# A change to a kernel

A Trainium2 kernel in raw Bass. Each change is traced through the code before it is run; then its result is given, and at the end why.

## The inputs

The reference program's inputs, by name, type and shape:

~~~text
x: float32 [128, 64, 128]
ctx_1024: float32 [128, 64, 128]
L0_ffn_gate_w: float32 [8, 128]
L0_ffn_w1: float32 [8, 128, 128]
L0_ffn_b1: float32 [8, 128]
L0_ffn_w2: float32 [8, 128, 128]
L0_ffn_b2: float32 [8, 128]
L0_ffn_w3: float32 [8, 128, 128]
L0_ffn_b3: float32 [8, 128]
L0_ffn_sw1: float32 [256, 128]
L0_ffn_sw2: float32 [256, 128]
L0_ffn_sw3: float32 [128, 256]
L1_xattn_Wq: float32 [128, 128]
L1_xattn_bq: float32 [128]
L1_xattn_qk_b: float32 [128]
L1_xattn_Wv: float32 [128, 128]
L1_xattn_bv: float32 [128]
L1_ffn_clip_x: float32 [1]
L1_ffn_clip_down: float32 [1]
L1_ffn_w_gate: float32 [352, 128]
L1_ffn_w_up: float32 [352, 128]
L1_ffn_w_down: float32 [128, 352]
~~~

## The kernel

This version passes the check below. Parts that the changes do not touch are left out, as marked.

~~~python
from contextlib import ExitStack
import concourse.bass as bass
from concourse import mybir
fp32 = mybir.dt.float32
fp32r = mybir.dt.float32r
bf16 = mybir.dt.bfloat16
i32 = mybir.dt.int32
ALU = mybir.AluOpType
ACT = mybir.ActivationFunctionType
AX = mybir.AxisListType
RMAX = bass.bass_isa.ReduceOp.max
P = 128
TOK = 8192
SEQ = 64
CH = 512
TPC = CH // P
NCH = TOK // CH
NT = TOK // P
EARLY = NT - 2 * TPC
E = 8
NB_FFN = 3
I_FFN = 352
EPS = 1e-5
QMAX = 127.0
MAGIC = 12582912.0
SPLIT = (0, 1, 2, 3, 4, 5, 6, 7)
WHOLE = tuple(e for e in range(E) if e not in SPLIT)
W1, W3, SW1, SW2, W2 = 0, 8, 16, 18, 20
NW = W2 + len(SPLIT)
SW3, W2_WHOLE = 0, 2
NF = W2_WHOLE + len(WHOLE)
SCORE_SCALE = (P / 16) ** -0.5
def build(nc, x, ctxT, wall, wfull, biases, b3rep, b3pick, gateT, wqT, wvT, wgu, wd, clips, ident, causal, down8, out):
    x_v = x.rearrange("(t p) d -> p t d", p=P)
    out_v = out.rearrange("(t p) d -> p t d", p=P)
    weight_dram = nc.dram_tensor("weight_by_tile", (NT * E, P), fp32).ap()
    mask_dram = nc.dram_tensor("mask_by_tile", (NT * E, P), bf16).ap()
    with ExitStack() as ctx:
        def sb(name, shape, dt=fp32):
            return ctx.enter_context(nc.sbuf_tensor(name, shape, dt))
        def sem(name):
            return ctx.enter_context(nc.semaphore(name))
        def tile4(ap):
            return ap.rearrange("p (t n) -> p t n", t=TPC)
        X = sb("X", [P, TOK])
# ... lines 46 to 87 left out
        HT = NT // 2
        GW = HT * E
# ... lines 90 to 118 left out
        magic_t = sb("magic_t", [P, 1])
        clip = sb("clip", [P, 2])
        table_out = sb("table_out", [P, 1])
        sig = sb("sig", [P, 2])
        stat = sb("stat", [P, 2, TPC, 6])
        mv_now = sb("mv_now", [P, 2, TPC, 2])
# ... lines 125 to 140 left out
        bank = [ctx.enter_context(nc.psum_tensor(f"bank{i}", [P, CH], fp32)) for i in range(8)]
# ... lines 142 to 157 left out
        LOADS = [(0, 1), (1, 1), (2, 1), (3, 1), (4, 4), (8, 8)]
        x_dma = [sem(f"x_dma{i}") for i in range(len(LOADS))]
        c_dma = [sem(f"c_dma{i}") for i in range(len(LOADS))]
        names = """consts weights_dma small_dma landed tables pool_consts act_consts
            amax_done wscale_done wgu_rounded wd_rounded diag_done wprep_pe wprep_done bqk_done b3_step b3_ready
            stat1_done stats1 sqrt1 recip1 xn_done base_done ctx_copied s_done sm_done o_done x1_done stat2_done stats2
            sqrt2 recip2 n2_done t2_done n2_copied n2_stored logits_done wh_done wl_done
            route shifted exp_g expclip routed route_t tr_copied
            weight_stored mask_stored
            wb_dma0 wb_dma1 mk_dma nh_done nl_done xs_done xh_done xl_done p1_done p3_done p2_done
# ... lines 168 to 174 left out
        S = {n: sem(n) for n in names}
        def has(c, lag=0):
            return not isinstance(c, int) or 0 <= c - lag < NCH
        def skewed(engine, slot, lag):
            for c in range(lag):
                slot(c)
            with engine.Fori(lag, NCH) as c:
                slot(c)
            for c in range(NCH, NCH + lag):
                slot(c)
        def paired(engine, slot, lag, head=8, peeled=0, first=0):
            for c in range(first, head):
                slot(c, c % 2)
            with engine.Fori(head // 2, (NCH - peeled) // 2) as j:
                slot(2 * j, 0)
                slot(2 * j + 1, 1)
            for c in range(NCH - peeled, NCH + lag):
                slot(c, c % 2)
        def wait(engine, name, value):
            if not isinstance(value, int) or value > 0:
                engine.wait_ge(S[name], value)
        block = ctx.enter_context(nc.Block())
        @block.sync
        def _(sp):
            def load(i):
                c0, n = LOADS[i]
                sp.dma_start(X[:, c0 * CH:(c0 + n) * CH].rearrange("p (t d) -> p t d", d=P),
                             x_v[:, c0 * TPC:(c0 + n) * TPC, :]).then_inc(x_dma[i], 16)
                if i >= 2:
                    sp.dma_start(ctx_t[:, c0 * CH:(c0 + n) * CH], ctxT[:, c0 * CH:(c0 + n) * CH]).then_inc(c_dma[i], 16)
            def arrived(i):
                sp.wait_ge(x_dma[i], 16)
                sp.wait_ge(c_dma[i], 16)
                sp.sem_inc(S["landed"], LOADS[i][1])
# ... lines 209 to 219 left out
            arrived(3)
            small = ((bias[:, :], biases), (d8[:, :], down8), (b3a, b3rep), (pick[:, :], b3pick), (clip[:, :], clips.partition_broadcast(P)))
            for dst, src in small:
                sp.dma_start(dst, src).then_inc(S["small_dma"], 16)
            sp.dma_start(wstage, wall[:, 0:W2, :]).then_inc(S["weights_dma"], 16)
            sp.dma_start(w2stage, wall[:, W2:NW, :]).then_inc(S["weights_dma"], 16)
# ... lines 226 to 228 left out
            def store_routes(half):
                sp.wait_ge(S["tr_copied"], half + 1)
                rows = slice(half * GW, (half + 1) * GW)
                for dram, tr, stored in ((weight_dram, g_tr, "weight_stored"), (mask_dram, g_mtr, "mask_stored")):
                    sp.dma_start(dram[rows, :].rearrange("(g p) k -> p g k", p=P), tr.rearrange("p (g k) -> p g k", k=P))\
                        .then_inc(S[stored], 16)
                sp.wait_ge(S["weight_stored"], 16 * (half + 1))
                sp.wait_ge(S["mask_stored"], 16 * (half + 1))
# ... lines 237 to 239 left out
            def broadcast(c, half):
                src = w_v[bass.ds(c, 1), :, half * 512:half * 512 + 512]
                src = src.rearrange("c t n -> (c t) n").partition_broadcast(P)
                sp.dma_start(wb[:, half, :, :], src).then_inc(S[f"wb_dma{half}"], 16)
            def masks(c):
                for part in range(3):
                    dst = mk[part * E:(part + 1) * E, bass.ds((c % 2) * CH, CH)].rearrange("e (t k) -> e t k", t=TPC)
                    src = k_v[bass.ds(c, 1), :, :, :].rearrange("c e t k -> (c e) t k")
                    sp.dma_start(dst, src).then_inc(S["mk_dma"], 16)
# ... lines 249 to 257 left out
            def hold(name, value):
                sp.wait_ge(S[name], value)
                sp.sem_inc(S["sp_held"], 1)
            def next_chunk(c):
                hold("xs_done", E * c - 4)
                broadcast(c, 0)
                hold("xs_done", E * c)
                broadcast(c, 1)
# ... lines 266 to 283 left out
        def _(pe):
# ... lines 285 to 288 left out
            def stage_a(c, p):
# ... lines 290 to 304 left out
                if has(c, 5):
                    wait(pe, "n2_done", c - 4)
                    wait(pe, "n2_stored", c - 6)
                    for t in range(TPC):
                        cols = slice(t * P, (t + 1) * P)
                        last = nc.tensor.transpose(t2_bank[1 - p][:, cols], n2[:, 1 - p, cols], id32[:, :])
                    last.then_inc(S["t2_done"], 1)
                if has(c, 6):
                    wait(pe, "n2_copied", c - 5)
                    for t in range(TPC):
                        half = 1 if isinstance(c, int) and c - 6 >= NCH // 2 else 0
                        col = ((c - 6 - half * NCH // 2) * TPC + t) * E
                        last = mm(logits_bank[half][:, bass.ds(col, E)], n2_now[:, p, t * P:(t + 1) * P],
                                  gate_w[:, :], start=True, stop=True)
                    last.then_inc(S["logits_done"], 1)
                if isinstance(c, int) and c == 18:
                    transpose_routes(0)
            def transpose_routes(half):
                pe.wait_ge(S["routed"], half + 1)
                for g in range(2):
                    cols = slice(g * P, (g + 1) * P)
                    nc.tensor.transpose(tr_bank[half][:, cols], g_a[:, cols], id32[:, :])
                    last = nc.tensor.transpose(mtr_bank[half][:, cols], g_mask[:, cols], id16[:, :])
                last.then_inc(S["route_t"], 1)
            paired(pe, stage_a, 6, peeled=2)
            def mm3(out, w, hi, lo, start=True, stop=True):
                mm(out, wh[:, w, :], hi, start=start, stop=False)
                mm(out, wh[:, w, :], lo, start=False, stop=False)
                return mm(out, wl[:, w, :], hi, start=False, stop=stop)
            def shared_block(c, i):
                mm3(bank[6][:, :], SW1 + i, nh[:, :], nl[:, :])
                mm3(bank[7][:, :], SW2 + i, nh[:, :], nl[:, :]).then_inc(S["ab_done"], 1)
            def stage_b(c, e):
                n = E * c + e
                here = has(c)
                if here and e == 0:
                    wait(pe, "nh_done", c + 1)
                    wait(pe, "nl_done", c + 1)
                    wait(pe, "zz_done", c)
                    wait(pe, "x2_done", c)
                    wait(pe, "mk_dma", 48 * (c + 1))
                    if isinstance(c, int) and c == 1:
                        wait(pe, "tr_copied", 2)
                    shared_block(c, 0)
                if here:
                    wait(pe, "xh_done", n + 1)
                    wait(pe, "xl_done", n + 1)
                    wait(pe, "silu_done", n - 1)
                    if (e - 2) % E in SPLIT:
                        wait(pe, "hh_done", split_count(c if e >= 2 else c - 1, (e - 2) % E))
                    mm3(p1_bank[e % 2], W1 + e, xh[:, e % 4, :], xl[:, e % 4, :]).then_inc(S["p1_done"], 1)
                    wait(pe, "m3_done", n - 1)
                    mm3(p3_bank[e % 2], W3 + e, xh[:, e % 4, :], xl[:, e % 4, :], stop=False)
                    mm(p3_bank[e % 2], b3s[:, e, :], mk[:, bass.ds((c % 2) * CH, CH)], start=False, stop=True)\
                        .then_inc(S["p3_done"], 1)
                k = (e - 3) % E
                if step_exists(c, e, 3):
                    wait(pe, "prod_done", n - 4)
                    if k in SPLIT:
                        wait(pe, "hh_done", split_count(c if e >= 3 else c - 1, k))
                        wait(pe, "hl_done", split_count(c if e >= 3 else c - 1, k))
                        mm3(p2_bank[k % 2], W2 + SPLIT.index(k), hh[:, k % 4, :], hl[:, k % 2, :])\
                            .then_inc(S["p2_done"], 1)
                    else:
                        wait(pe, "silu_done", n - 2)
                        mm(p2_bank[k % 2], wf[:, W2_WHOLE + WHOLE.index(k), :], hid_b[:, k % 4, :], start=True, stop=True)\
                            .then_inc(S["p2_done"], 1)
                if here and e == 2:
                    wait(pe, "ga_done", 2 * c + 1)
                    wait(pe, "g_done", 2 * c + 1)
                    shared_block(c, 1)
                if isinstance(c, int) and (c, e) == (0, 6):
                    wait(pe, "g_done", 2)
                    transpose_routes(1)
                if here and e == 5:
                    wait(pe, "g_done", 2 * c + 2)
                    wait(pe, "ga_done", 2 * c + 2)
                    for i in range(2):
                        last = mm(bank[6][:, :], wf[:, SW3 + i, :], gg[:, i, :], start=i == 0, stop=i == 1)
                    last.then_inc(S["z_done"], 1)
                if isinstance(c, int) and (c, e) == (NCH, 4):
                    wait(pe, "c_weights", 32)
                    wait(pe, "m3_done", E * NCH)
                    wait(pe, "prod_done", E * NCH)
                    stage_c(0, 0)
                if e == 6 and has(c, 1):
                    wait(pe, "acc_done", E * c)
                    wait(pe, "g_done", 2 * c + 2 if here else 2 * NCH)
                    for t in range(TPC):
                        cols = slice(t * P, (t + 1) * P)
                        last = nc.tensor.transpose(bank[7][:, cols], yf[:, cols], id32[:, :])
                    last.then_inc(S["yt_done"], 1)
            pe.wait_ge(S["wh_done"], 1)
            pe.wait_ge(S["wl_done"], 2)
            pe.wait_ge(S["b3_ready"], 1)
            pe.wait_ge(S["shifted"], 2)
            pe.wait_ge(S["tr_copied"], 1)
            def stage_c(c, p):
                if has(c):
                    wait(pe, "n3_done", c + 1)
                    wait(pe, "n3t_done", c)
                    for t in range(TPC):
                        cols = slice(t * P, (t + 1) * P)
                        last = nc.tensor.transpose(bank[0][:, cols], n3[:, p, cols], id32[:, :])
                    last.then_inc(S["t3_done"], 1)
                    wait(pe, "vt_done", c)
                    mm(bank[1][:, :], wv[:, :], ctx_t[:, bass.ts(c, CH)], start=True, stop=True).then_inc(S["vt_pe"], 1)
                if has(c, 2):
                    wait(pe, "probs_done", c - 1)
                    wait(pe, "pt_done", c - 2)
                    for t in range(TPC):
                        last = nc.tensor.transpose(bank[4][:, t * P:(t + 1) * P], pr[p][:, t, :], id32[:, :])
                    last.then_inc(S["pt_pe"], 1)
                if has(c):
                    wait(pe, "n3t_done", c + 1)
                    wait(pe, "qt_done", c)
                    mm(bank[2][:, :], wq[:, :], n3_t[:, p, :], start=True, stop=True).then_inc(S["qt_pe"], 1)
                if has(c, 1):
                    wait(pe, "vt_done", c)
                    wait(pe, "v_done", c - 1)
                    for t in range(TPC):
                        cols = slice(t * P, (t + 1) * P)
                        last = nc.tensor.transpose(bank[3][:, cols], v_t[:, 1 - p, cols], id32[:, :])
                    last.then_inc(S["v_pe"], 1)
                if has(c, 2):
                    wait(pe, "pt_done", c - 1)
                    wait(pe, "v_done", c - 1)
                    wait(pe, "x3_done", c - 2)
                    for t in range(TPC):
                        cols = slice(t * P, (t + 1) * P)
                        last = mm(bank[6][:, cols], pr_t[:, p, cols], v_tok[:, p, cols], start=True, stop=True)
                    last.then_inc(S["o3_pe"], 1)
                if has(c):
                    wait(pe, "qt_done", c + 1)
                    wait(pe, "vt_done", c + 1)
                    wait(pe, "sub_done", c - 1)
                    if isinstance(c, int) and c == 1:
                        wait(pe, "x2_done", NCH + 1)
                    for t in range(TPC):
                        for half in range(2):
                            cols = slice(t * P + half * SEQ, t * P + half * SEQ + SEQ)
                            last = mm(sc_bank[p][half * SEQ:(half + 1) * SEQ, t * SEQ:(t + 1) * SEQ], q_t[:, p, cols],
                                      v_t[:, p, cols], start=True, stop=True)
                    last.then_inc(S["sc_pe"], 1)
            steps(pe, stage_b)
            paired(pe, stage_c, 2, head=4, first=1)
            pe.wait_ge(S["vt_done"], NCH)
            pe.wait_ge(S["qt_done"], NCH)
            pe.wait_ge(S["v_done"], NCH)
            pe.wait_ge(S["pr_zero"], 1)
            pe.wait_ge(S["wgu_rounded"], 1)
            for b in range(2 * NB_FFN):
                nc.tensor.transpose(wgu_pe[:, b * P:(b + 1) * P], wgu_q[:, b * P:(b + 1) * P], id16[:, :])
            pe.wait_ge(S["wd_rounded"], 1)
            for b in range(NB_FFN):
                nc.tensor.transpose(wd_pe[:, b * P:(b + 1) * P], wd_q[:, b * P:(b + 1) * P], id16[:, :])
            pe.wait_ge(S["diag_done"], 1)
            mm(down_pe, ones[:, :], wd_diag, start=True, stop=True).then_inc(S["wprep_pe"], 1)
            def stage_d1(c, p):
                if has(c, 2):
                    wait(pe, "xq_done", c - 1)
                    for i, b in enumerate((2, 0, 1)):
                        if b == 2:
                            wait(pe, "up_done", c - 2)
                        else:
                            wait(pe, "h_done", 2 * (c - 3) + i)
                        for k in (b, NB_FFN + b):
                            last = mm(bank[1 + k][:, :], wgq[:, k * P:(k + 1) * P], xq[:, p, :], start=True, stop=True)
                        last.then_inc(S["gu_done"], 1)
                if has(c, 1):
                    wait(pe, "qn_done", c)
                    wait(pe, "xq_done", c - 2)
                    for t in range(TPC):
                        cols = slice(t * P, (t + 1) * P)
                        last = nc.tensor.transpose(t4_bank[1 - p][:, cols], qn[:, 1 - p, cols], id16[:, :])
                    last.then_inc(S["t4_done"], 1)
            pe.wait_ge(S["wprep_done"], 1)
            paired(pe, stage_d1, 2, head=4)
            def stage_d2(c, p):
                wait(pe, "hq_dve", c + 1)
                wait(pe, "hq_act", c + 1)
                wait(pe, "scaled_done", c - 1)
                for t in range(TPC):
                    for b in range(NB_FFN):
                        last = mm(down_bank[p][:, t * P:(t + 1) * P], hq[:, p, b * CH + t * P:b * CH + (t + 1) * P],
                                  wdq[:, b * P:(b + 1) * P], start=b == 0, stop=b == NB_FFN - 1)
                last.then_inc(S["down_done"], 1)
            paired(pe, stage_d2, 0, head=2)
        @block.scalar
        def _(act):
            A = nc.scalar.activation
            for i in range(2):
                cols = slice(LOADS[i][0] * CH, (LOADS[i][0] + LOADS[i][1]) * CH)
                act.dma_start(ctx_t[:, cols], ctxT[:, cols]).then_inc(c_dma[i], 16)
            act.wait_ge(S["act_consts"], 1)
            def load_table(function):
                A(table_out[:, :], eps_t[:, :], function).then_inc(S["tables"], 1)
            load_table(ACT.Sqrt)
            def stage_a(c, p):
                if has(c, 1):
                    wait(act, "aggr1_done", c)
                    wait(act, "recip1", c - 2)
                    A(sd_a[:, 0, 1 - p, :], mv_a[:, 0, 1 - p, :, 1], ACT.Sqrt, bias=eps_t[:, :]).then_inc(S["sqrt1"], 1)
                if has(c):
                    wait(act, "landed", c + 1)
                    wait(act, "s_done", c - 1)
                    A(ctx_now[:, p, :], ctx_t[:, bass.ts(c, CH)], ACT.Copy).then_inc(S["ctx_copied"], 1)
                if has(c, 4):
                    wait(act, "aggr2_done", c - 3)
                    wait(act, "recip2", c - 5)
                    A(sd_a[:, 1, p, :], mv_a[:, 1, p, :, 1], ACT.Sqrt, bias=eps_t[:, :]).then_inc(S["sqrt2"], 1)
                if has(c, 6):
                    wait(act, "t2_done", c - 5)
                    wait(act, "logits_done", c - 7)
                    A(n2_now[:, p, :], t2_bank[p], ACT.Copy).then_inc(S["n2_copied"], 1)
                    A(n2_t[:, bass.ts(c - 6, CH)], t2_bank[p], ACT.Copy).then_inc(S["n2_stored"], 1)
                if has(c, 1):
                    wait(act, "nb1_done", c)
                    wait(act, "o_done", c - 2)
                    wait(act, "base_done", c - 2)
                    for t in range(TPC):
                        last = A(xn[:, 1 - p, t * P:(t + 1) * P], X[:, bass.ds(((c - 1) * TPC + t) * P, P)], ACT.Identity,
                                 scale=rs_a[:, 0, 1 - p, t:t + 1], bias=nb_a[:, 1 - p, t:t + 1])
                    last.then_inc(S["xn_done"], 1)
                if isinstance(c, int) and c == 14:
                    route_exp(0)
                if isinstance(c, int) and c in (16, 17):
                    act.wait_ge(S["weights_dma"], 48)
                    if c == 16:
                        A(wh[:, W2:NW, :], w2stage, ACT.Copy)
                    else:
                        A(wh[:, 0:W2, :], wstage, ACT.Copy).then_inc(S["wh_done"], 1)
                if isinstance(c, int) and c == 18:
                    copy_routes(0)
            def split_high(c):
                A(nh[:, :], n2_t[:, bass.ts(c, CH)], ACT.Copy).then_inc(S["nh_done"], 1)
            def route_exp(half):
                act.wait_ge(S["shifted"], half + 1)
                A(g_sc, g_a, ACT.Exp).then_inc(S["exp_g"], 1)
            def copy_routes(half):
                act.wait_ge(S["route_t"], half + 1)
                A(g_tr, tr_bank[half], ACT.Copy)
                A(g_mtr, mtr_bank[half], ACT.Copy).then_inc(S["tr_copied"], 1)
            paired(act, stage_a, 6, peeled=2)
            split_high(0)
            route_exp(1)
            act.wait_ge(S["small_dma"], 80)
            A(sig[:, :], clip[:, :], ACT.Exp, scale=-1.0).then_inc(S["expclip"], 1)
            load_table(ACT.Silu)
            def stage_b(c, e):
                n = E * c + e
                here = has(c)
                if isinstance(c, int) and (c, e) == (1, 1):
                    copy_routes(1)
                if here and e in (3, 6):
                    i = e // 3 - 1
                    wait(act, "ab_done", 2 * c + i + 1)
                    wait(act, "g_done", 2 * c + i)
                    A(ga, bank[6][:, :], ACT.Silu).then_inc(S["ga_done"], 1)
                if e == 1 and has(c, 1):
                    wait(act, "z_done", c)
                    wait(act, "zz_added", c - 1)
                    A(zz, bank[6][:, :], ACT.Copy).then_inc(S["zz_done"], 1)
                k = (e - 3) % E
                if step_exists(c, e, 3):
                    wait(act, "p1_done", n - 2)
                    wait(act, "hl_done", n - 4)
                    A(hid_b[:, k % 2, :], p1_bank[k % 2], ACT.Silu, bias=bias[:, k:k + 1]).then_inc(S["silu_done"], 1)
                    if k in SPLIT:
                        wait(act, "p2_done", n - 6)
                        A(hh[:, k % 4, :], p1_bank[k % 2], ACT.Silu, bias=bias[:, k:k + 1]).then_inc(S["hh_done"], 1)
                if here:
                    wait(act, "xs_done", n + 1)
                    wait(act, "p3_done", n - 3)
                    A(xh[:, e % 4, :], xs[:, e % 2, :], ACT.Copy).then_inc(S["xh_done"], 1)
                if step_exists(c, e, 3):
                    wait(act, "p3_done", n - 2)
                    wait(act, "prod_done", n - 6)
                    A(m3[:, k % 4, :], p3_bank[k % 2], ACT.Copy).then_inc(S["m3_done"], 1)
                if isinstance(c, int) and (c, e) == (NCH, 3):
                    sqrt3(0)
                if e == 6 and chunk_follows(c):
                    wait(act, "ab_done", 2 * (c + 1))
                    split_high(c + 1)
            def sqrt3(part):
                tiles = slice(0, EARLY) if part == 0 else slice(EARLY, NT)
                act.wait_ge(S["stats3"], NCH if part else NCH - 2)
                A(sd[2][:, tiles], mv[2][:, tiles, 1], ACT.Sqrt, bias=eps_t[:, :]).then_inc(S["sqrt3"], 1)
            steps(act, stage_b)
            act.wait_ge(S["bqk_done"], 1)
            act.wait_ge(S["pr_zero"], 1)
            def stage_c(c, p):
                if has(c):
                    wait(act, "t3_done", c + 1)
                    wait(act, "qt_pe", c - 1)
                    A(n3_t[:, p, :], bank[0][:, :], ACT.Copy).then_inc(S["n3t_done"], 1)
                    wait(act, "vt_pe", c + 1)
                    wait(act, "v_pe", c - 1)
                    wait(act, "sc_pe", c - 1)
                    A(v_t[:, p, :], bank[1][:, :], ACT.Identity, bias=bias[:, 18:19]).then_inc(S["vt_done"], 1)
                if has(c, 2):
                    wait(act, "pt_pe", c - 1)
                    wait(act, "o3_pe", c - 3)
                    A(pr_t[:, p, :], bank[4][:, :], ACT.Copy).then_inc(S["pt_done"], 1)
                if isinstance(c, int) and c == 1:
                    sqrt3(1)
                if has(c, 1):
                    wait(act, "sub_done", c)
                    wait(act, "pt_pe", c - 2)
                    for half in range(2):
                        rows = slice(half * SEQ, (half + 1) * SEQ)
                        A(pr[1 - p][rows, :, half * SEQ:(half + 1) * SEQ], sc[rows, 1 - p, :, :], ACT.Exp, scale=SCORE_SCALE)\
                            .then_inc(S["exp_done"], 1)
                if has(c):
                    wait(act, "qt_pe", c + 1)
                    A(q_t[:, p, :], bank[2][:, :], ACT.Identity, bias=bqk[:, :]).then_inc(S["qt_done"], 1)
                if has(c, 1):
                    wait(act, "v_pe", c)
                    wait(act, "o3_pe", c - 2)
                    A(v_tok[:, 1 - p, :], bank[3][:, :], ACT.Copy).then_inc(S["v_done"], 1)
            paired(act, stage_c, 2, head=4)
            for tiles, chunks in ((slice(0, EARLY), NCH - 2), (slice(EARLY, NT), NCH)):
                act.wait_ge(S["stats4"], chunks)
                A(sd[3][:, tiles], mv[3][:, tiles, 1], ACT.Sqrt, bias=eps_t[:, :]).then_inc(S["sqrt4"], 1)
            load_table(ACT.Silu)
            act.wait_ge(S["wprep_pe"], 1)
            A(wgq[:, :], wgu_pe, ACT.Copy)
            A(wdq[:, :], wd_pe, ACT.Copy)
            A(down_scale[:, :], down_pe, ACT.Copy).then_inc(S["wprep_done"], 1)
            act.wait_ge(S["step_done"], 1)
            def stage_d1(c, p):
                if has(c, 2):
                    for i, b in enumerate((2, 0, 1)):
                        wait(act, "gu_done", 3 * (c - 2) + i + 1)
                        if b == 2:
                            wait(act, "h2_done", c - 2)
                        else:
                            wait(act, "h_done", 2 * (c - 3) + i)
                        A(sg[:, b * CH:(b + 1) * CH], bank[1 + b][:, :], ACT.Silu, scale=wgu_i[:, b:b + 1])\
                            .then_inc(S["sg_done"], 1)
                        if b == 2:
                            A(up_2, bank[6][:, :], ACT.Identity, scale=wgu_i[:, 5:6]).then_inc(S["up_done"], 1)
                if has(c, 1):
                    wait(act, "t4_done", c)
                    wait(act, "gu_done", 3 * (c - 2))
                    A(xq[:, 1 - p, :], t4_bank[1 - p], ACT.Copy).then_inc(S["xq_done"], 1)
            paired(act, stage_d1, 2, head=4)
            act.wait_ge(S["qs_dve"], 2)
            def stage_d2(c, p):
                if has(c, 2):
                    wait(act, "hmagic_done", c - 1)
                    wait(act, "down_done", c - 3)
                    A(hq[:, p, 2 * CH:3 * CH], arena[:, bass.ds(((c - 2) * 3 + 2) * CH, CH)], ACT.Identity,
                      bias=minus_magic_t[:, :]).then_inc(S["hq_act"], 1)
                if has(c):
                    wait(act, "hclamp_done", c + 1)
                    hid = arena[:, bass.ds(c * 3 * CH, 3 * CH)]
                    A(hid, hid, ACT.Identity, scale=qs[:, 1, 3:4], bias=magic_t[:, :]).then_inc(S["hmagic_done"], 1)
            paired(act, stage_d2, 2, head=4)
        @block.vector
        def _(dve):
            V = nc.vector
# ... lines 667 to 683 left out
            def stats_rows(norm, c):
                for t in range(TPC):
                    last = V.bn_stats(stat[:, norm % 2, t, :], X[:, bass.ds((c * TPC + t) * P, P)])
                last.then_inc(S[f"stat{norm + 1}_done"], 1)
            def stats_aggregate(norm, c):
                dve.wait_ge(S[f"stat{norm + 1}_done"], c + 1)
                dve.sem_inc(S["dve_held"], 1)
                for t in range(TPC):
                    last = V.bn_aggr(mv_now[:, norm % 2, t, :], stat[:, norm % 2, t, :])
                last.then_inc(S[f"aggr{norm + 1}_done"], 1)
            def stats_keep(norm, c):
                dve.wait_ge(S[f"aggr{norm + 1}_done"], c + 1)
                V.tensor_copy(mv[norm][:, bass.ds(c * TPC, TPC), :], mv_now[:, norm % 2, :, :]).then_inc(S[f"stats{norm + 1}"], 1)
            def rows_a(norm, c):
                wait(dve, f"aggr{norm + 1}_done", c)
                stats_rows(norm, c)
            def aggregate_a(norm, c, p, used):
                for name in used:
                    wait(dve, name, c - 1)
                wait(dve, f"stat{norm + 1}_done", c + 1)
                dve.sem_inc(S["dve_held"], 1)
                for t in range(TPC):
                    last = V.bn_aggr(mv_a[:, norm, p, t, :], stat[:, norm, t, :])
                last.then_inc(S[f"aggr{norm + 1}_done"], 1)
            def stage_a(c, p):
                if has(c):
                    wait(dve, "landed", c + 1)
                    rows_a(0, c)
                if has(c, 1):
                    wait(dve, "sqrt1", c)
                    wait(dve, "xn_done", c - 2)
                    V.reciprocal(rs_a[:, 0, 1 - p, :], sd_a[:, 0, 1 - p, :]).then_inc(S["recip1"], 1)
                if has(c, 4):
                    aggregate_a(1, c - 4, p, ("sqrt2", "centred1"))
                if has(c, 1):
                    wait(dve, "recip1", c)
                    V.scalar_tensor_tensor(nb_a[:, 1 - p, :], mv_a[:, 0, 1 - p, :, 0], -1.0, rs_a[:, 0, 1 - p, :],
                                           ALU.mult, ALU.mult).then_inc(S["nb1_done"], 1)
                if has(c, 3):
                    wait(dve, "o_done", c - 2)
                    wait(dve, "base_done", c - 2)
                    cols = bass.ts(c - 3, CH)
                    V.tensor_tensor(X[:, cols], X[:, cols], o_bank[1 - p], ALU.add).then_inc(S["x1_done"], 1)
                if has(c):
                    aggregate_a(0, c, p, ("sqrt1", "nb1_done"))
                if has(c, 1):
                    wait(dve, "s_done", c)
                    wait(dve, "o_done", c - 2)
                    V.tensor_tensor(tile4(sm[:, 1 - p, :]), tile4(s_bank[1 - p]), cm[:, :].rearrange("p (a n) -> p a n", a=1)
                                    .broadcast_to([P, TPC, P]), ALU.mult).then_inc(S["sm_done"], 1)
                if isinstance(c, int) and c in (15, 16, 17):
                    route(0, 2 * c - 29)
                if has(c, 4):
                    wait(dve, "sqrt2", c - 3)
                    wait(dve, "n2_done", c - 5)
                    V.reciprocal(rs_a[:, 1, p, :], sd_a[:, 1, p, :]).then_inc(S["recip2"], 1)
                if has(c, 3):
                    wait(dve, "x1_done", c - 2)
                    rows_a(1, c - 3)
                if isinstance(c, int) and c in (14, 15, 16, 17):
                    route(0, 2 * c - 28)
            count = [0]
            def link(instruction):
                count[0] += 1
                instruction.then_inc(S["route"], 1)
                dve.wait_ge(S["route"], count[0])
            def by_expert(ap):
                return ap.rearrange("p (t e) -> p t e", e=E)
            def per_tile(ap):
                return ap.rearrange("p (t a) -> p t a", a=1).broadcast_to([P, HT, E])
            def route(half, part):
                first = d8[:, :].rearrange("p (a e) -> p a e", a=1).broadcast_to([P, HT, E])
                if part == 0:
                    dve.wait_ge(S["logits_done"], (half + 1) * NCH // 2)
                    dve.wait_ge(S["small_dma"], 80)
                    logits = by_expert(logits_bank[half][:, 0:GW])
                    link(V.tensor_reduce(g_m, logits, AX.X, ALU.max))
                    if half == 1:
                        dve.wait_ge(S["route_t"], 1)
                    V.tensor_tensor(by_expert(g_a), logits, per_tile(g_m), ALU.subtract).then_inc(S["shifted"], 1)
                if part == 1:
                    dve.wait_ge(S["exp_g"], half + 1)
                    link(V.tensor_reduce(g_r, by_expert(g_sc), AX.X, ALU.add))
                    link(V.reciprocal(g_m, g_r))
                    link(V.tensor_tensor(by_expert(g_sc), by_expert(g_sc), per_tile(g_m), ALU.mult))
                if part in (2, 4):
                    src, hot = (g_sc, g_b) if part == 2 else (g_a, g_c)
                    link(V.tensor_reduce(g_m, by_expert(src), AX.X, ALU.max))
                    link(V.tensor_tensor(by_expert(hot), by_expert(src), per_tile(g_m), ALU.is_equal))
                    link(V.tensor_tensor(by_expert(hot), by_expert(hot), first, ALU.mult))
                if part in (3, 5):
                    hot = g_b if part == 3 else g_c
                    link(V.tensor_reduce(g_m, by_expert(hot), AX.X, ALU.max))
                    link(V.tensor_tensor(by_expert(hot), by_expert(hot), per_tile(g_m), ALU.is_equal))
                if part == 3:
                    link(V.scalar_tensor_tensor(g_a, g_b, -2.0, g_sc, ALU.mult, ALU.add))
                if part == 5:
                    link(V.tensor_tensor(g_b, g_b, g_c, ALU.add))
                if part == 6:
                    V.tensor_tensor(g_a, g_sc, g_b, ALU.mult)
                    V.tensor_copy(g_mask, g_b).then_inc(S["routed"], 1)
            def split_low(c):
                wait(dve, "nh_done", c + 1)
                V.tensor_tensor(nl[:, :], n2_t[:, bass.ts(c, CH)], nh[:, :].bitcast(fp32), ALU.subtract)\
                    .then_inc(S["nl_done"], 1)
            paired(dve, stage_a, 4, peeled=2)
            dve.wait_ge(S["wh_done"], 1)
            for stage, first, end in ((wstage, 0, W2), (w2stage, W2, NW)):
                V.tensor_tensor(wl[:, first:end, :], stage, wh[:, first:end, :].bitcast(fp32), ALU.subtract)\
                    .then_inc(S["wl_done"], 1)
            split_low(0)
            route(1, 0)
            def stage_b(c, e):
                n = E * c + e
                here = has(c)
                if here:
                    half = e // 4
                    wait(dve, f"wb_dma{half}", 16 * (c + 1))
                    wait(dve, "xh_done", n - 1)
                    wait(dve, "xl_done", n - 1)
                    V.tensor_tensor(tile4(xs[:, e % 2, :]), tile4(n2_t[:, bass.ts(c, CH)]),
                                    wb[:, half, :, e % 4 * P:(e % 4 + 1) * P], ALU.mult).then_inc(S["xs_done"], 1)
                if step_exists(c, e, 1):
                    k = (e - 1) % E
                    wait(dve, "xh_done", n)
                    wait(dve, "p3_done", n - 4)
                    V.tensor_tensor(xl[:, k % 4, :], xs[:, k % 2, :], xh[:, k % 4, :].bitcast(fp32), ALU.subtract)\
                        .then_inc(S["xl_done"], 1)
                if step_exists(c, e, 6):
                    k = (e - 6) % E
                    wait(dve, "p2_done", n - 5)
                    wait(dve, "m3_done", n - 5)
                    wait(dve, "acc_done", n - 9)
                    V.scalar_tensor_tensor(prod[:, k % 4, :], p2_bank[k % 2], bias[:, 8 + k:9 + k], m3[:, k % 4, :],
                                           ALU.add, ALU.mult).then_inc(S["prod_done"], 1)
                if isinstance(c, int) and (c, e) == (NCH, 6):
                    prepare_d()
                if here and e in (3, 6):
                    i = e // 3 - 1
                    wait(dve, "ga_done", 2 * c + i + 1)
                    wait(dve, "z_done", c)
                    V.tensor_tensor(gg[:, i, :], bank[7][:, :], ga, ALU.mult).then_inc(S["g_done"], 1)
                if e == 7 and chunk_follows(c):
                    wait(dve, "ab_done", 2 * (c + 1))
                    split_low(c + 1)
                if isinstance(c, int) and c == 0 and e < 6:
                    route(1, e + 1)
                if isinstance(c, int) and (c, e) == (NCH, 4):
                    recip3(0)
                if isinstance(c, int) and (c, e) == (0, 7):
                    dve.wait_ge(S["small_dma"], 80)
                    V.tensor_tensor(bqk[:, :], bias[:, 16:17], bias[:, 17:18], ALU.add).then_inc(S["bqk_done"], 1)
                    dve.wait_ge(S["expclip"], 1)
                    link(V.tensor_scalar(sig[:, :], sig[:, :], 1.0, None, ALU.add))
                    link(V.reciprocal(sig[:, :], sig[:, :]))
                if e == 1 and has(c, 2):
                    wait(dve, "yt_done", c)
                    cols = bass.ts(c - 2, CH)
                    V.tensor_tensor(X[:, cols], X[:, cols], bank[7][:, :], ALU.add).then_inc(S["x2_done"], 1)
                if e == 2 and has(c, 2):
                    wait(dve, "x2_done", c)
                    stats_rows(2, c - 2)
                if e == 3 and has(c, 2):
                    stats_aggregate(2, c - 2)
                    stats_keep(2, c - 2)
            def recip3(part):
                tiles = slice(0, EARLY) if part == 0 else slice(EARLY, NT)
                dve.wait_ge(S["sqrt3"], part + 1)
                V.reciprocal(rs[2][:, tiles], sd[2][:, tiles]).then_inc(S["recip3"], 1)
            steps(dve, stage_b)
            def stage_c(c, p):
                if isinstance(c, int) and c == 1:
                    recip3(1)
                if has(c, 1):
                    wait(dve, "sc_pe", c)
                    wait(dve, "sub_done", c - 1)
                    raw = sc_bank[1 - p].rearrange("p (t k) -> p t k", t=TPC)
                    V.tensor_reduce(mx[:, :], raw, AX.X, ALU.max).then_inc(S["max_done"], 1)
                x3 = X[:, bass.ts(c - 3, CH)] if has(c, 3) else None
                if has(c, 3):
                    wait(dve, "o3_pe", c - 2)
                    V.tensor_tensor(x3, x3, bank[6][:, :], ALU.add).then_inc(S["x3_done"], 1)
                if has(c, 1):
                    wait(dve, "max_done", c)
                    wait(dve, "exp_done", 2 * (c - 2))
                    V.tensor_tensor(sc[:, 1 - p, :, :], raw, mx[:, :].rearrange("p (t a) -> p t a", a=1)
                                    .broadcast_to([P, TPC, SEQ]), ALU.subtract).then_inc(S["sub_done"], 1)
                if has(c, 3):
                    wait(dve, "x3_done", c - 2)
                    stats_rows(3, c - 3)
                    stats_aggregate(3, c - 3)
                if has(c, 5):
                    wait(dve, "centred4", c - 4)
                    V.tensor_reduce(row_max[:, bass.ts(c - 5, TPC)], tile4(centred[:, bass.ts(c - 5, CH)]), AX.X, ALU.max,
                                    apply_absolute_value=True).then_inc(S["row_max_done"], 1)
                if has(c, 1):
                    wait(dve, "exp_done", 2 * c)
                    wait(dve, "rinv_done", c - 1)
                    V.tensor_reduce(rsum[:, :], pr[1 - p], AX.X, ALU.add).then_inc(S["sum_done"], 1)
                if has(c, 3):
                    stats_keep(3, c - 3)
                if has(c, 1):
                    wait(dve, "sum_done", c)
                    wait(dve, "probs_done", c - 2)
                    V.reciprocal(rinv[:, 1 - p, :], rsum[:, :]).then_inc(S["rinv_done"], 1)
            paired(dve, stage_c, 5, head=6)
            dve.wait_ge(S["sqrt4"], 2)
            V.reciprocal(rs[3][:, :], sd[3][:, :]).then_inc(S["recip4"], 1)
# ... lines 892 to 894 left out
            def link_d(instruction):
                steps_done[0] += 1
                instruction.then_inc(S["qs_step"], 1)
                dve.wait_ge(S["qs_step"], steps_done[0])
            def quant_scale(j):
                dve.wait_ge(S["qs_all"], j + 1)
                link_d(V.scalar_tensor_tensor(qs[:, j, 2:3], qs[:, j, 1:2], 1.0 / QMAX, sig[:, j:j + 1], ALU.mult, ALU.mult))
                link_d(V.reciprocal(qs[:, j, 3:4], qs[:, j, 2:3]))
            link_d(V.tensor_tensor(norm_max, row_max, rs[3][:, :], ALU.mult))
# ... lines 904 to 957 left out
        def _(pool):
            G = nc.gpsimd
# ... lines 960 to 968 left out
            def link(instruction):
                count[0] += 1
                instruction.then_inc(S["b3_step"], 1)
                pool.wait_ge(S["b3_step"], count[0])
            def prepare_b3(part):
                if part == 0:
                    pool.wait_ge(S["small_dma"], 80)
                    rest = b3a
                else:
# ... lines 978 to 989 left out
            def per_token(ap):
                return ap.rearrange("p (t a) -> p t a", a=1).broadcast_to([P, TPC, P])
            def normalise(dst, mean, inverse, c, centred, done):
                G.tensor_tensor(tile4(dst), tile4(X[:, bass.ts(c, CH)]), mean.broadcast_to([P, TPC, P]), ALU.subtract)\
                    .then_inc(S[centred], 1)
                pool.wait_ge(S[centred], c + 1)
                G.tensor_tensor(tile4(dst), tile4(dst), per_token(inverse), ALU.mult).then_inc(S[done], 1)
            def stage_a(c, p):
                if has(c):
                    wait(pool, "xn_done", c + 1)
                    cols = bass.ts(c, CH)
                    G.tensor_tensor(X[:, cols], X[:, cols], xn[:, p, :], ALU.add).then_inc(S["base_done"], 1)
                if has(c, 3):
                    wait(pool, "recip2", c - 2)
                    wait(pool, "t2_done", c - 4)
                    normalise(n2[:, 1 - p, :], mv_a[:, 1, 1 - p, :, 0:1], rs_a[:, 1, 1 - p, :], c - 3, "centred1", "n2_done")
                if isinstance(c, int) and c in (16, 17, 18):
                    prepare_b3(c - 16)
            paired(pool, stage_a, 3, peeled=2)
            def stage_b(c, e):
                if e in SPLIT and has(c):
                    wait(pool, "silu_done", E * c + e + 1)
                    wait(pool, "hh_done", split_count(c, e))
                    wait(pool, "p2_done", E * c + e - 1)
                    G.tensor_tensor(hl[:, e % 2, :], hid_b[:, e % 2, :], hh[:, e % 4, :].bitcast(fp32),
                                    ALU.subtract).then_inc(S["hl_done"], 1)
                if isinstance(c, int) and (c, e) == (NCH, 1):
                    pool.wait_ge(S["xl_done"], E * NCH)
                    pool.wait_ge(S["nh_done"], NCH)
                    pool.wait_ge(S["xs_done"], E * NCH)
                    G.memset(ones, 1.0)
                    G.memset(pr_flat, 0.0).then_inc(S["pr_zero"], 1)
                    pool.wait_ge(S["recip3"], 1)
                    stage_c(0, 0)
                if step_exists(c, e, 4) and e != 4:
                    k, chunk = (e - 4) % E, c if e > 4 else c - 1
                    n = E * chunk + k
                    wait(pool, "prod_done", n + 1)
                    wait(pool, "acc_done", n - 1 if k == 1 else n)
                    if k == 5:
                        wait(pool, "zz_added", chunk + 1)
                    if k == 7:
                        wait(pool, "yt_done", chunk + 1)
                        if isinstance(chunk, int) and chunk == 0:
                            wait(pool, "weight_stored", 32)
                            wait(pool, "mask_stored", 32)
                    G.tensor_tensor(yf if k == 7 else yy, prod[:, 0, :] if k == 1 else yy, prod[:, k % 4, :], ALU.add)\
                        .then_inc(S["acc_done"], 2 if k == 1 else 1)
                    if k == 4:
                        wait(pool, "acc_done", n + 1)
                        wait(pool, "zz_done", chunk + 1)
                        G.tensor_tensor(yy, yy, zz, ALU.add).then_inc(S["zz_added"], 1)
            def stage_c(c, p):
                if has(c, 3):
                    wait(pool, "rinv_done", c - 2)
                    G.tensor_tensor(pr[1 - p], pr[1 - p], per_token(rinv[:, 1 - p, :]), ALU.mult).then_inc(S["probs_done"], 1)
                if isinstance(c, int) and c == 3:
                    pool.wait_ge(S["recip3"], 2)
                if has(c):
                    wait(pool, "t3_done", c - 1)
                    tiles = bass.ts(c, TPC)
                    normalise(n3[:, p, :], mv[2][:, tiles, 0:1], rs[2][:, tiles], c, "centred2", "n3_done")
                if has(c, 5):
                    wait(pool, "stats4", c - 4)
                    mean = mv[3][:, bass.ts(c - 5, TPC), 0:1].broadcast_to([P, TPC, P])
                    G.tensor_tensor(tile4(centred[:, bass.ts(c - 5, CH)]), tile4(X[:, bass.ts(c - 5, CH)]), mean, ALU.subtract)\
                        .then_inc(S["centred4"], 1)
# ... lines 1057 to 1062 left out
            def stage_d1(c, p):
                if has(c):
                    tiles = bass.ts(c, TPC)
                    wait(pool, "norm_m_done", c - 1)
                    G.tensor_tensor(tile4(norm_q[:, p, :]), tile4(centred[:, bass.ts(c, CH)]), per_token(step_scale[:, tiles]),
                                    ALU.mult).then_inc(S["norm_q_done"], 1)
                if has(c, 2):
                    wait(pool, "up_done", c - 1)
                    G.tensor_tensor(arena[:, bass.ds(((c - 2) * 3 + 2) * CH, CH)], up_2, sg[:, 2 * CH:3 * CH], ALU.mult)\
                        .then_inc(S["h2_done"], 1)
# ... lines 1073 to 1080 left out
def split_count(c, e):
    return len(SPLIT) * c + sum(k <= e for k in SPLIT)
def step_exists(c, e, lag):
    return not isinstance(c, int) or 0 <= E * c + e - lag < E * NCH
def chunk_follows(c):
    return not isinstance(c, int) or c < NCH - 1
def steps(engine, step):
    for n in range(E + E // 2):
        step(n // E, n % E)
    with engine.Fori(1, NCH - 1) as c:
        for e in range(E // 2, E):
            step(c, e)
        for e in range(E // 2):
            step(c + 1, e)
    for n in range(E * (NCH - 1) + E // 2, E * (NCH + 2)):
        step(n // E, n % E)
def kernel(x, ctx_1024, L0_ffn_gate_w, L0_ffn_w1, L0_ffn_b1, L0_ffn_w2, L0_ffn_b2, L0_ffn_w3, L0_ffn_b3, L0_ffn_sw1,
# ... lines 1098 to 1122 left out
    down8 = np.tile(np.arange(E, 0, -1, dtype=f32), (P, 1))
# ... lines 1124 to 1135 left out
    args = {k: nc.dram_tensor(f"in_{k}", v.shape, mybir.dt.from_np(v.dtype), kind="ExternalInput").ap() for k, v in ins.items()}
    args["out"] = nc.dram_tensor("out", (TOK, P), fp32, kind="ExternalOutput").ap()
# ... lines 1138 to 1141 left out
~~~

## The check

Each version is built for the chip and then run in the instruction-level simulator with its race detector on. The run must end, and the outputs must be finite and agree with the reference within bounds. A version can fail by a data race, a semaphore race, a deadlock, NaN or inf, wrong values, a read of memory that it has not written, or a refusal by the build. The simulator fills memory that was never written with NaN and refuses most reads of bytes that still belong to an earlier tile.

## Change 1, to the kernel above

~~~diff
--- before.py
+++ after.py
@@ -397,6 +397,7 @@
             pe.wait_ge(S["wh_done"], 1)
             pe.wait_ge(S["wl_done"], 2)
             pe.wait_ge(S["b3_ready"], 1)
+            pe.wait_ge(S["n2_stored"], NCH)
             pe.wait_ge(S["shifted"], 2)
             pe.wait_ge(S["tr_copied"], 1)
             def stage_c(c, p):
@@ -536,6 +537,7 @@
                         A(wh[:, 0:W2, :], wstage, ACT.Copy).then_inc(S["wh_done"], 1)
                 if isinstance(c, int) and c == 18:
                     copy_routes(0)
+                    split_high(0)
             def split_high(c):
                 A(nh[:, :], n2_t[:, bass.ts(c, CH)], ACT.Copy).then_inc(S["nh_done"], 1)
             def route_exp(half):
@@ -546,11 +548,6 @@
                 A(g_tr, tr_bank[half], ACT.Copy)
                 A(g_mtr, mtr_bank[half], ACT.Copy).then_inc(S["tr_copied"], 1)
             paired(act, stage_a, 6, peeled=2)
-            split_high(0)
-            route_exp(1)
-            act.wait_ge(S["small_dma"], 80)
-            A(sig[:, :], clip[:, :], ACT.Exp, scale=-1.0).then_inc(S["expclip"], 1)
-            load_table(ACT.Silu)
             def stage_b(c, e):
                 n = E * c + e
                 here = has(c)
@@ -577,6 +574,11 @@
                     wait(act, "xs_done", n + 1)
                     wait(act, "p3_done", n - 3)
                     A(xh[:, e % 4, :], xs[:, e % 2, :], ACT.Copy).then_inc(S["xh_done"], 1)
+                if isinstance(c, int) and (c, e) == (0, 0):
+                    route_exp(1)
+                    act.wait_ge(S["small_dma"], 80)
+                    A(sig[:, :], clip[:, :], ACT.Exp, scale=-1.0).then_inc(S["expclip"], 1)
+                    load_table(ACT.Silu)
                 if step_exists(c, e, 3):
                     wait(act, "p3_done", n - 2)
                     wait(act, "prod_done", n - 6)
@@ -792,7 +794,6 @@
                 V.tensor_tensor(wl[:, first:end, :], stage, wh[:, first:end, :].bitcast(fp32), ALU.subtract)\
                     .then_inc(S["wl_done"], 1)
             split_low(0)
-            route(1, 0)
             def stage_b(c, e):
                 n = E * c + e
                 here = has(c)
@@ -803,6 +804,8 @@
                     wait(dve, "xl_done", n - 1)
                     V.tensor_tensor(tile4(xs[:, e % 2, :]), tile4(n2_t[:, bass.ts(c, CH)]),
                                     wb[:, half, :, e % 4 * P:(e % 4 + 1) * P], ALU.mult).then_inc(S["xs_done"], 1)
+                if isinstance(c, int) and (c, e) == (0, 0):
+                    route(1, 0)
                 if step_exists(c, e, 1):
                     k = (e - 1) % E
                     wait(dve, "xh_done", n)
~~~

### Trace

1. The hunks in order.
- PE, before `stage_b`: adds `pe.wait_ge(S["n2_stored"], NCH)`, value 16, beside the waits on `shifted` 2 and `tr_copied` 1.
- ACT `stage_a` at `c == 18`: adds `split_high(0)` after `copy_routes(0)`. It reads `n2_t` chunk 0, writes `nh` and increments `nh_done`.
- ACT after `paired`: removes `split_high(0)`, `route_exp(1)`, the wait on `small_dma` 80, the `sig` exponential and `load_table(ACT.Silu)`.
- ACT `stage_b` at (0,0): adds the last four of these after the `xh` copy.
- DVE: removes `route(1, 0)` after `split_low(0)`, and adds it in `stage_b` at (0,0) after the `xs` product. It touches `logits_bank[1]`, `g_m`, `g_a`, `route` and `shifted`.

2. Does the new call run exactly once? `paired(act, stage_a, 6, peeled=2)` gives integers 0..7, a `Fori` over j = 4..6 (c = 8..13), then integers 14..21. Step c = 18 is in the unrolled tail, so it runs once. `split_high` is a name in the same function, defined before `paired` is called. The later calls `split_high(c + 1)` start at 1. `nh_done` therefore still reaches 16, one per chunk.

3. Is `n2_t` chunk 0 complete when it is read at c = 18? ACT writes it at c = 6 and increments `n2_stored`; issue order on ACT alone does not establish completion. At c = 18 ACT has met `wait(act, "t2_done", c - 5)`, value 13. PE makes the thirteenth `t2_done` at its step 17, after `wait(pe, "n2_stored", c - 6)`, value 11. Eleven chunks had been stored, chunk 0 among them. The read is ordered by semaphores.

4. Can `copy_routes(0)` followed by `split_high(0)` stall stage A? `copy_routes(0)` waits for `route_t` 1, which PE gives at the end of its step 18. That wait existed already at the same place. `split_high` adds no wait. ACT goes on to c = 19, 20 and 21, where it still makes chunks 13, 14 and 15 of `n2_now` and `n2_t`. No cycle appears.

5. Moving `nh_done` weakens what it implies: it used to follow all 22 ACT steps, and now says nothing of steps 19..21. Which users relied on that? PE writes its stage B banks after `nh_done` 1, and ACT reads `t2_bank[p]` up to step 21. A PE write during such a read in the same bank and quadrant would be a collision, as the Trainium skill's PSUM page says. The new `n2_stored` 16 wait stands before `steps(pe, stage_b)`, and the last `n2_stored` belongs to the last read of `t2_bank`. That closes the PSUM side for ACT.

6. `logits_bank[1]` is now read later by DVE, in stage B. Could PE overwrite it? PE keeps `pe.wait_ge(S["shifted"], 2)` ahead of `stage_b`. The second `shifted` comes from the subtraction in `route(1, 0)`, the last reader of `logits_bank[1]`; the reduction before it is linked by `route`. Closed.

7. Does that wait now make a cycle? DVE reaches `route(1, 0)` after `wh_done`, `split_low(0)` (`nh_done` 1) and the `xs` product, whose wait is `wb_dma0` 16. The printed part of SP needs `tr_copied` 1 and the stores before the broadcast; ACT gives `tr_copied` at c = 18. The `xh_done` and `xl_done` waits have value -1 and vanish. `route(1, 0)` then waits for `logits_done` 16, made by PE at step 21, before its stage B. Then `route_t` 1 and `small_dma` 80 are met. PE stage B is not needed by any of them. The SP lines around the first broadcast are left out.

8. ACT at (0,0) by hand: `xs_done` 1 comes from DVE before `route(1, 0)`, so `xh` runs; then `route_exp(1)` waits for `shifted` 2, which DVE produces next with no further ACT event. DVE's `route(1, 1)`, still at e = 0, waits for `exp_g` 2, which ACT gives without another DVE event. Had the two moves been in opposite order on the two engines there would be a cycle; here xs, xh, shifted, exp is a chain.

9. The shared `g` buffers: `g_a` is overwritten in `route(1, 0)` after `dve.wait_ge(S["route_t"], 1)`, which follows PE's reading of the first half's `g_a` and `g_mask`. `g_sc` is overwritten by the exponential after `shifted` 2; its previous reader is `route(0, 6)`, before `routed` 1 and thus before `route_t` 1. Count by `link`: `count[0]` rises in DVE program order, so the moved reduction carries the next number.

10. Activation functions: the `xh` copy now precedes the exponential; the Trainium skill's ScalarE page says copy is filler in every set. The Silu load still comes before the first `silu_done` at step n = 3 and before `ga` at e = 3. `sig` needs `small_dma` 80, still waited for, and DVE reads it at (0,7) after `expclip`.

11. SBUF reuse is the remaining question. Before, `xs` slot 0 and `xh` slot 0 were written after `logits_done` 16, and `nh` and `nl` after ACT's last step. Now all four may be written while PE still reads `n2` and `n2_now` for the last chunks. If any shared bytes with those, it would race. By route_t 1 PE's `s` and `o` products are finished, and `n2_done` 14 at PE step 18 follows `base_done` 16 in Pool's order, so `xn`, `ctx_now` and `sm` are dead. The declarations of these buffers are left out, so a sharing with `n2` or `n2_now` is neither shown nor excluded.

12. Later stage B writes: `xs` slot 1 at (0,1) comes after `route(1, 1)`, hence after `logits_done` 16. `xl`, `m3`, `prod`, `hh` and `hl` come later still. Only the four early buffers of step 11 are exposed.

13. No printed line gives a failure. The riskiest new access is the PE stage B write into banks that ACT reads in steps 19..21, and `n2_stored` 16 closes it. The `logits_bank[1]` read is closed by `shifted` 2. The chain at (0,0) is free of a cycle. The forecast is a pass, with residual risk in a data race through an unseen sharing of `nh`, `nl`, `xs` or `xh` with the last `n2` buffers.

Verdict before the run: it passes the check (chance of passing: 68 in 100).

### Result

The version passed the check.

## Why change 1 passed

A near version failed with a data race:

~~~text
PsumBankConflict: PSUM bank conflict (core 0): PE WRITE(bank6) and the earlier Activation READ(bank6) both use PSUM bank 6, partitions 0-31, and nothing orders them: the earlier instruction is Activation instruction #153 and engine PE is only synchronized with Activation instructions through #152.
Prior Instruction I-2029 : ACT Activation out=[dt.float32@arena_set+15872:[[24576, 128], [1, 512]]] in=[dt.float32@bank6_set:[[512, 128], [1, 512]], 0, 1, 0] func=ActivationFunctionType.Copy  update:S[n2_stored]++1
[cut]
~~~

From that version to this one:

~~~diff
--- before.py
+++ after.py
@@ -398,4 +398,5 @@
             pe.wait_ge(S["wl_done"], 2)
             pe.wait_ge(S["b3_ready"], 1)
+            pe.wait_ge(S["n2_stored"], NCH)
             pe.wait_ge(S["shifted"], 2)
             pe.wait_ge(S["tr_copied"], 1)
~~~

The change could most easily have broken at PE's entry into `stage_b`. Formerly `split_high(0)` stood after `paired(act, stage_a, 6, peeled=2)`, so `nh_done` 1 came after every ACT read of `t2_bank`. Now it is issued at `c == 18`, while ACT still evacuates `t2_bank` in steps 19 to 21. PE's remaining waits reach the last `n2_copied`: logits step 21 waits for value 16. `shifted` 2 depends on those logits. Nothing else there covers the following copy into `n2_t`.

The near version lacks only `pe.wait_ge(S["n2_stored"], NCH)`. Its message names that copy, ACT #153, updating `n2_stored`, and says PE is synchronized only through #152. That is likely the last `n2_now` copy. The PE side is likely the first `mm3(bank[6][:, :], SW1 + i, ...)`; its instruction id is not printed. The added wait for 16 orders the last read before any stage B write.

The rule comes from the message: a write and a read of one bank and partitions by two different engines need an order. The PSUM page of the Trainium skill agrees by bank and quadrant, and reports a hardware error for such an overlap; the near version on a chip is not run.

The trace in hindsight. Step 5 decided it: it found that the earlier `nh_done` no longer covers ACT steps 19 to 21, and closed the `t2_bank` reads with `n2_stored` 16, exactly the near version's fault. The last sentence of step 8 before the chain is false where it says that the opposite order would make a cycle: DVE's first `xs` product and `route(1, 0)` wait for no ACT event of stage B, so either move made alone leaves no cycle either. Step 11 is too broad for `xh`: ACT writes it after its step 21, which waits for `t2_done` 16, so PE has by then finished with `n2` and only `n2_now` can still be read. Recounted: ACT makes chunks 13, 14, 15 at c = 19, 20, 21; `nh_done` still totals 16. Step 8's xs, xh, `shifted`, exp chain holds by the printed lines. Steps 7 and 11 lean on left-out lines: SP's first broadcast, the `s` and `o` products, and the buffer declarations. The run settles, for the simulator, step 11's doubt about `nh`, `nl`, `xs` and `xh` sharing bytes with the last `n2` buffers: no race was reported.

To carry over. When a signalling instruction is moved earlier on its engine, list the later reads its semaphore used to cover, and check that another engine's waits cover the last read of each PSUM bank, not merely the copy before it, before it writes that bank.
